# A change to a kernel

A Trainium2 kernel in Tile. Each change is traced through the code before it is run; then its result is given, and at the end why.

## The kernel

This version passes the check below. Lines that stand in the diff are not repeated here, as marked.

~~~python
from contextlib import ExitStack
import concourse.bass as bass
import concourse.tile as tile
from concourse import mybir
from concourse.bass import ts
from concourse.masks import make_identity
from concourse._compat import with_exitstack
F32 = mybir.dt.float32
AF = mybir.ActivationFunctionType
ALU = mybir.AluOpType
AX = mybir.AxisListType
PSUM = bass.MemoryType.PSUM
DRAM = bass.MemoryType.DRAM
P = 128
NS = 16
DR = 16
DCONV = 4
NE = 7
TOPK = 3
EPS = 1e-5
NG = 2
I32 = mybir.dt.int32
CW, CB, DTB, DD, AL = 0, 4, 5, 6, 7
NPAR = 7 + NS
@with_exitstack
def gated_ssm_moe(
    ctx: ExitStack,
    tc: tile.TileContext,
    x: bass.AP,
    ctxT: bass.AP,
    g: bass.AP,
    in_wT: bass.AP,
    par: bass.AP,
    x_wT: bass.AP,
    dt_wT: bass.AP,
    w1: bass.AP,
    wg: bass.AP,
    w2: bass.AP,
    ws1: bass.AP,
    wsg: bass.AP,
    ws2: bass.AP,
    gate_w: bass.AP,
    gate_bb: bass.AP,
    out: bass.AP,
):
    nc = tc.nc
    B, L, D = x.shape
    NC = D // P
    NK = ctxT.shape[1] // P
    NX = DR + 2 * NS
    NFULL = L * TOPK // P + 1
    NSLOT = (L * TOPK + NE * (P - 1)) // P
    const = ctx.enter_context(tc.tile_pool(name="const", bufs=1))
    one = ctx.enter_context(tc.tile_pool(name="one", bufs=1))
    two = ctx.enter_context(tc.tile_pool(name="two", bufs=2))
    store = ctx.enter_context(tc.tile_pool(name="store", bufs=1, space=DRAM))
    wpool = ctx.enter_context(tc.tile_pool(name="weights", bufs=2))
    small = ctx.enter_context(tc.tile_pool(name="small", bufs=2))
    dram = ctx.enter_context(tc.tile_pool(name="dram", bufs=2, space=DRAM))
    ps_h = ctx.enter_context(tc.tile_pool(name="ps_h", bufs=1, space=PSUM))
    ps_o = ctx.enter_context(tc.tile_pool(name="ps_o", bufs=1, space=PSUM))
# ... lines 62 to 69 stand in the diff
    nc.sync.dma_start(x_w, x_wT.rearrange("(c p) k -> p c k", p=P))
    dt_w = const.tile([DR, D], F32, tag="dt_w", name="dt_w")
# ... lines 72 to 83 stand in the diff
        nc.gpsimd.memset(tie[:, e, 0:e], 1.0)
    before = const.tile([P, P], F32, tag="before", name="before")
    nc.gpsimd.memset(before, 1.0)
    nc.gpsimd.affine_select(
        before, before, pattern=[[1, P]], compare_op=ALU.is_gt, fill=0.0, base=0, channel_multiplier=-1
    )
    every = const.tile([P, P], F32, tag="every", name="every")
    nc.gpsimd.memset(every, 1.0)
    full_at = const.tile([P, NC], F32, tag="full_at", name="full_at")
    nc.gpsimd.iota(full_at, pattern=[[P, NC]], base=0, channel_multiplier=0,
                   allow_small_or_imprecise_dtypes=True)
    slot_no = const.tile([P, NSLOT], F32, tag="slot_no", name="slot_no")
    nc.gpsimd.iota(slot_no, pattern=[[1, NSLOT]], base=0, channel_multiplier=0,
                   allow_small_or_imprecise_dtypes=True)
# ... lines 98 to 271 stand in the diff
        bj = bp.unsqueeze(2).to_broadcast(full)
        be = bp.unsqueeze(3).to_broadcast(full)
        nc.vector.tensor_tensor(gt, bj, be, ALU.is_gt)
        nc.vector.tensor_tensor(eq, bj, be, ALU.is_equal)
        nc.vector.tensor_tensor(eq, eq, tie.unsqueeze(1).to_broadcast(full), ALU.mult)
# ... lines 277 to 296 stand in the diff
        nc.vector.tensor_tensor(
            filled,
            off[:, NC, :].unsqueeze(2).to_broadcast([P, NE, NC]),
            full_at.unsqueeze(1).to_broadcast([P, NE, NC]),
            ALU.is_gt,
        )
        tiles = tile_("tiles", [NE])
        nc.vector.tensor_reduce(tiles, filled, AX.X, ALU.add)
        upto = tile_("upto", [NE])
        nc.vector.tensor_tensor_scan(upto, every[:, 0:NE], tiles, 0.0, ALU.mult, ALU.add)
        nc.vector.tensor_tensor(tiles, upto, tiles, ALU.subtract)
        pos = tile_("pos", [NC, NE])
        nc.vector.tensor_tensor(pos, pc[:, 0], off[:, 0:NC, :], ALU.add)
# ... lines 310 to 333 stand in the diff
            slot_no.unsqueeze(2).to_broadcast([P, NSLOT, NE]),
            upto.unsqueeze(1).to_broadcast([P, NSLOT, NE]),
            ALU.is_ge,
        )
        expert = tile_("expert", [NSLOT])
        nc.vector.tensor_reduce(expert, past, AX.X, ALU.add)
# ... lines 340 to 473 stand in the diff
    import concourse.tile as _tile
    from concourse import mybir as _mybir
    from concourse.bass_utils import run_bass_kernel_spmd as _run
    a = {k: _np.asarray(v) for k, v in inputs.items()}
    pre = "L0_xattn_"
    nch = a[pre + "D"].shape[0]
    col = lambda v: v.reshape(nch, -1)
    par = _np.concatenate(
        [col(a[pre + k]) for k in ("conv_w", "conv_b", "dt_proj_b", "D", "A_log")], axis=1
    )
    par = par.reshape(nch // P, P, NPAR).transpose(1, 0, 2)
    f = "L0_ffn_"
    ins = [
        ("x", a["x"]),
        ("ctxT", a["ctx_1024"].transpose(0, 2, 1)),
        ("g", _np.stack([a["g_xattn"], a["g_ffn"]], axis=1)),
        ("in_wT", a[pre + "in_proj_w"].T),
        ("par", par),
        ("x_wT", a[pre + "x_proj_w"].T),
        ("dt_wT", a[pre + "dt_proj_w"].T),
        ("w1", a[f + "W1"]), ("wg", a[f + "Wg"]), ("w2", a[f + "W2"]),
        ("ws1", a[f + "Ws1"]), ("wsg", a[f + "Wsg"]), ("ws2", a[f + "Ws2"]),
        ("gate_w", a[f + "gate_w"]),
        ("gate_bb", _np.concatenate([a[f + "gate_b"], a[f + "biases"]])[None, :]),
    ]
    nc = _bacc.Bacc("TRN2", target_bir_lowering=False, num_devices=1)
    arrays, args = {}, []
    for name, v in ins:
        v = _np.ascontiguousarray(v)
        arrays[f"in_{name}_dram"] = v
        args.append(
            nc.dram_tensor(f"in_{name}_dram", v.shape, _mybir.dt.from_np(v.dtype), kind="ExternalInput").ap()
        )
    args.append(nc.dram_tensor("out_0_dram", a["x"].shape, _mybir.dt.float32, kind="ExternalOutput").ap())
    with _tile.TileContext(nc) as tc:
        gated_ssm_moe(tc, *args)
    r = _run(nc, [arrays], core_ids=[0])
    return r.results[0]["out_0_dram"]
~~~

## The check

Each version is built for the chip and then run in the instruction-level simulator with its race detector on. The run must end, and the outputs must be finite and agree with the reference within bounds. A version can fail by a data race, a semaphore race, a deadlock, NaN or inf, wrong values, a read of memory that it has not written, or a refusal by the build. The simulator fills memory that was never written with NaN and refuses most reads of bytes that still belong to an earlier tile. Tile gives a tile its slot at its first write; tiles of one tag take their slots in the order in which the code first writes them, while other ready work may be reordered; a deadlock over slots is found when the kernel is built.

## Change 1, to the kernel above

~~~diff
--- before.py
+++ after.py
@@ -62,8 +62,18 @@
     ps_t = ctx.enter_context(tc.tile_pool(name="ps_t", bufs=2, space=PSUM))
     ps_s = ctx.enter_context(tc.tile_pool(name="ps_s", bufs=1, space=PSUM))
     ps_a = ctx.enter_context(tc.tile_pool(name="ps_a", bufs=2, space=PSUM))
+    ctx.enter_context(tc.manual_schedule())
     in_w = const.tile([P, NK, D], F32, tag="in_w", name="in_w")
     nc.sync.dma_start(in_w, in_wT.rearrange("(k p) e -> p k e", p=P))
+    def load_ctx(b):
+        cT = one.tile([P, NK, L], F32, tag="cT", name=f"cT_{b}")
+        nc.sync.dma_start(cT, ctxT[b].rearrange("(k p) l -> p k l", p=P))
+        return cT
+    def load_x(b):
+        xx = two.tile([P, NC, D], F32, tag="xx", name=f"xx_{b}")
+        nc.sync.dma_start(xx, x[b].rearrange("(c p) d -> p c d", p=P))
+        return xx
+    ctxs, xxs = {0: load_ctx(0)}, {}
     pr = const.tile([P, NC, NPAR], F32, tag="pr", name="pr")
     nc.sync.dma_start(pr, par)
     x_w = const.tile([P, NC, NX], F32, tag="x_w", name="x_w")
@@ -72,12 +82,18 @@
     nc.sync.dma_start(dt_w, dt_wT)
     gs = const.tile([P, 2], F32, tag="gs", name="gs")
     nc.sync.dma_start(gs, g.to_broadcast([P, 2]))
+    xxs[0] = load_x(0)
     gw = const.tile([P, NC, NE], F32, tag="gw", name="gw")
-    gbb = const.tile([P, 2, NE], F32, tag="gbb", name="gbb")
+    nc.sync.dma_start(gw, gate_w.rearrange("(c p) e -> p c e", p=P))
+    gb = const.tile([NE, 1], F32, tag="gb", name="gb")
+    nc.sync.dma_start(gb, gate_bb[:, 0:NE].rearrange("o e -> e o"))
+    bias = const.tile([P, NE], F32, tag="bias", name="bias")
+    nc.sync.dma_start(bias, gate_bb[:, NE : 2 * NE].to_broadcast([P, NE]))
+    between = const.tile([P, 1], F32, tag="between", name="between")
+    mhalf = const.tile([P, NC], F32, tag="mhalf", name="mhalf")
+    nc.gpsimd.memset(mhalf, -0.5)
     ident = const.tile([P, P], F32, tag="ident", name="ident")
     make_identity(nc, ident)
-    mhalf = const.tile([P, NC], F32, tag="mhalf", name="mhalf")
-    nc.gpsimd.memset(mhalf, -0.5)
     tie = const.tile([P, NE, NE], F32, tag="tie", name="tie")
     nc.gpsimd.memset(tie, 0.0)
     for e in range(1, NE):
@@ -98,174 +114,192 @@
     choice = const.tile([P, TOPK], F32, tag="choice", name="choice")
     nc.gpsimd.iota(choice, pattern=[[1, TOPK]], base=0, channel_multiplier=0,
                    allow_small_or_imprecise_dtypes=True)
-    xs = store.tile([NSLOT * P, D], F32, tag="xs", name="xs")
+    xs = [store.tile([NSLOT * P, D], F32, tag=f"xs{k}", name=f"xs{k}") for k in range(2)]
     ys = store.tile([NSLOT * P, D], F32, tag="ys", name="ys")
     empty = two.tile([P, D], F32, tag="xn", bufs=NC, name="empty")
     nc.gpsimd.memset(empty, 0.0)
-    nc.scalar.dma_start(
-        xs.rearrange("(i p) d -> p i d", p=P), empty.unsqueeze(1).to_broadcast([P, NSLOT, D])
-    )
-    nc.scalar.dma_start(
-        ys[NFULL * P :, :].rearrange("(i p) d -> p i d", p=P),
-        empty.unsqueeze(1).to_broadcast([P, NSLOT - NFULL, D]),
-    )
+    def clear():
+        for dst, n in ((xs[0], 0), (ys, NFULL), (xs[1], 0)):
+            nc.sync.dma_start(
+                dst[n * P :, :].rearrange("(i p) d -> p i d", p=P),
+                empty.unsqueeze(1).to_broadcast([P, NSLOT - n, D]),
+            )
     tg = const.tile([P, 2], F32, tag="tg", name="tg")
     nc.scalar.activation(tg, gs, AF.Tanh)
     a_neg = const.tile([P, NC, NS], F32, tag="a_neg", name="a_neg")
     nc.scalar.activation(a_neg, pr[:, :, AL : AL + NS], AF.Exp)
-    nc.vector.tensor_scalar(a_neg, a_neg, -1.0, None, ALU.mult)
-    def norm_stats(xx, what):
-        st = small.tile([P, NC, 6], F32, tag="st", name=f"st_{what}")
-        mv = small.tile([P, NC, 2], F32, tag=f"mv{what[0]}", name=f"mv_{what}")
-        for c in range(NC):
-            nc.vector.bn_stats(st[:, c, :], xx[:, c, :])
-            nc.vector.bn_aggr(mv[:, c, :], st[:, c, :])
+    def stats(st, mv, xx, c):
+        nc.vector.bn_stats(st[:, c, :], xx[:, c, :])
+        nc.vector.bn_aggr(mv[:, c, :], st[:, c, :])
+    def row_scale(mv, what):
         ve = small.tile([P, NC], F32, tag="ve", name=f"ve_{what}")
         nc.vector.tensor_scalar(ve, mv[:, :, 1], EPS, None, ALU.add)
         rstd = small.tile([P, NC], F32, tag=f"rstd{what[0]}", name=f"rstd_{what}")
         nc.gpsimd.tensor_tensor(rstd, ve, mhalf, ALU.pow)
-        return mv, rstd
-    def load(b):
-        cT = one.tile([P, NK, L], F32, tag="cT", name=f"cT_{b}")
-        nc.sync.dma_start(cT, ctxT[b].rearrange("(k p) l -> p k l", p=P))
-        xx = two.tile([P, NC, D], F32, tag="xx", name=f"xx_{b}")
-        nc.sync.dma_start(xx, x[b].rearrange("(c p) d -> p c d", p=P))
-        return cT, xx
-    def ssm(b, cT, xx, done):
-        mv, rstd = norm_stats(xx, f"z_{b}")
-        nmr = small.tile([P, NC], F32, tag="nmr", name=f"nmr_{b}")
+        nmr = small.tile([P, NC], F32, tag=f"nmr{what[0]}", name=f"nmr_{what}")
         nc.vector.scalar_tensor_tensor(nmr, mv[:, :, 0], -1.0, rstd, ALU.mult, ALU.mult)
+        return rstd, nmr
+    state = {}
+    def pre(b):
+        cT = ctxs.pop(b)
         u = one.tile([P, NC, L], F32, tag="u", name=f"u_{b}")
+        xcs = []
+        def silu(c):
+            nc.scalar.activation(u[:, c, :], xcs[c], AF.Silu)
         for c in range(NC):
-            pin = ps_s.tile([P, L], F32, tag="s", name=f"pin_{b}_{c}")
+            pin = spare(f"pin_{b}_{c}")
             for k in range(NK):
                 nc.tensor.matmul(pin, in_w[:, k, ts(c, P)], cT[:, k, :], start=(k == 0), stop=(k == NK - 1))
-            xp = two.tile([P, L + DCONV - 1], F32, tag="xp", name=f"xp_{b}_{c}")
-            nc.gpsimd.memset(xp[:, 0 : DCONV - 1], 0.0)
-            nc.scalar.copy(xp[:, DCONV - 1 :], pin)
             xc = two.tile([P, L], F32, tag="t", bufs=3, name=f"xc_{b}_{c}")
+            xcs.append(xc)
             last = CW + DCONV - 1
-            nc.vector.tensor_scalar(
-                xc, xp[:, DCONV - 1 :], pr[:, c, last : last + 1], pr[:, c, CB : CB + 1], ALU.mult, ALU.add
+            nc.scalar.activation(
+                xc, pin, AF.Identity, bias=pr[:, c, CB : CB + 1], scale=pr[:, c, last : last + 1]
             )
-            for k in range(DCONV - 1):
+            for k in range(1, DCONV):
                 nc.vector.scalar_tensor_tensor(
-                    xc, xp[:, k : k + L], pr[:, c, CW + k : CW + k + 1], xc, ALU.mult, ALU.add
+                    xc[:, k:], pin[:, 0 : L - k], pr[:, c, last - k : last - k + 1], xc[:, k:],
+                    ALU.mult, ALU.add,
                 )
-            nc.scalar.activation(u[:, c, :], xc, AF.Silu)
-            yield
-        pxd = ps_s.tile([P, L], F32, tag="s", name=f"pxd_{b}")
+            if c > 0:
+                silu(c - 1)
+            yield 2.3
+        silu(NC - 1)
+        pxd = spare(f"pxd_{b}")
         for c in range(NC):
             nc.tensor.matmul(pxd[:NX, :], x_w[:, c, :], u[:, c, :], start=(c == 0), stop=(c == NC - 1))
         xd = one.tile([NX, L], F32, tag="xd", name=f"xd_{b}")
         nc.scalar.copy(xd, pxd[:NX, :])
         rows = dram.tile([2, NS, L], F32, tag="rows", name=f"rows_{b}")
         nc.sync.dma_start(rows.rearrange("k n l -> (k n) l"), xd[DR:NX, :])
+        bcs = {0: load_bc(b, rows, 0), NG: load_bc(b, rows, NG)}
+        yield 2.0
         delta = one.tile([P, NC, L], F32, tag="delta", name=f"delta_{b}")
         y = one.tile([P, NC, L], F32, tag="y", name=f"y_{b}")
         z = [two.tile([P, NG, L], F32, tag="h", name=f"z_{b}_{i}") for i in range(NC // NG)]
         for c in range(NC):
-            pdt = ps_s.tile([P, L], F32, tag="s", name=f"pdt_{b}_{c}")
+            pdt = spare(f"pdt_{b}_{c}")
             nc.tensor.matmul(pdt, dt_w[:, ts(c, P)], xd[0:DR, :], start=True, stop=True)
-            nc.vector.tensor_scalar(delta[:, c, :], pdt, pr[:, c, DTB : DTB + 1], None, ALU.add)
-            zc = z[c // NG][:, c % NG, :]
-            nc.vector.scalar_tensor_tensor(zc, delta[:, c, :], -1.0, delta[:, c, :], ALU.mult, ALU.min)
-            nc.scalar.activation(zc, zc, AF.Exp)
-        yield
+            dtb = pr[:, c, DTB : DTB + 1]
+            nc.scalar.activation(z[c // NG][:, c % NG, :], pdt, AF.Abs, bias=dtb)
+            nc.scalar.activation(delta[:, c, :], pdt, AF.Relu, bias=dtb)
+            yield 1.0
+        for i in range(NC // NG):
+            nc.scalar.activation(z[i], z[i], AF.Exp, scale=-1.0)
+        yield 1.5
         for i in range(NC // NG):
             nc.scalar.activation(y[:, i * NG : (i + 1) * NG, :], z[i], AF.Ln, bias=1.0)
+        yield 1.0
         for c in range(NC):
             zc = z[c // NG][:, c % NG, :]
             wm = two.tile([P, L], F32, tag="t", bufs=3, name=f"wm_{b}_{c}")
-            nc.vector.tensor_scalar(wm, zc, 1.0, -1.0, ALU.add, ALU.add)
-            nc.vector.tensor_tensor(wm, zc, wm, ALU.subtract)
-            nc.vector.tensor_tensor(wm, wm, y[:, c, :], ALU.add)
-            nc.vector.scalar_tensor_tensor(delta[:, c, :], delta[:, c, :], 0.0, wm, ALU.max, ALU.add)
-            nc.vector.tensor_scalar(y[:, c, :], u[:, c, :], pr[:, c, DD : DD + 1], None, ALU.mult)
+            nc.vector.tensor_scalar(wm, zc, 1.0, None, ALU.add)
+            nc.vector.scalar_tensor_tensor(wm, wm, 1.0, zc, ALU.subtract, ALU.subtract)
+            nc.vector.tensor_tensor(wm, y[:, c, :], wm, ALU.subtract)
+            nc.vector.tensor_tensor(delta[:, c, :], delta[:, c, :], wm, ALU.add)
+            nc.scalar.activation(y[:, c, :], u[:, c, :], AF.Copy, scale=pr[:, c, DD : DD + 1])
             nc.vector.tensor_tensor(u[:, c, :], u[:, c, :], delta[:, c, :], ALU.mult)
-            yield
-        before_it = None
-        def in_turn(inst):
-            nonlocal before_it
-            if before_it is not None:
-                tc.add_manual_dep(
-                    inst.ins, before_it.ins.name,
-                    mybir.DependencyInfo(mybir.DependencyClass.NoSync, mybir.DependencyReason.DATA),
-                )
-            before_it = inst
+            yield 3.0
+        state[b] = u, delta, y, rows, bcs
+    def load_bc(b, rows, g0):
+        bc = two.tile([P, 2, NG, L], F32, tag="bc", name=f"bc_{b}_{g0}")
+        nc.sync.dma_start(bc, rows[:, g0 : g0 + NG, :].partition_broadcast(P))
+        return bc
+    def loop(b):
+        u, delta, y, rows, bcs = state[b]
+        szs, gates = [], []
         for g0 in range(0, NS, NG):
-            bc = two.tile([P, 2, NG, L], F32, tag="bc", name=f"bc_{b}_{g0}")
-            nc.sync.dma_start(bc, rows[:, g0 : g0 + NG, :].partition_broadcast(P))
+            bc = bcs.pop(g0)
             for c in range(NC):
                 who = f"{b}_{g0}_{c}"
                 h = two.tile([P, NG, L], F32, tag="h", name=f"h_{who}")
                 nc.gpsimd.tensor_tensor(
                     h, bc[:, 0], u[:, c, :].unsqueeze(1).to_broadcast([P, NG, L]), ALU.mult
                 )
+                if g0 + NG == NS and c > 0:
+                    gates.append((y[:, c - 1, :], szs[c - 1]))
+                    nc.gpsimd.tensor_tensor(y[:, c - 1, :], y[:, c - 1, :], szs[c - 1], ALU.mult)
                 for j in range(NG):
                     da = ps_a.tile([P, L], F32, tag="da", name=f"da_{who}_{j}")
                     nc.scalar.activation(
                         da, delta[:, c, :], AF.Exp, scale=a_neg[:, c, g0 + j : g0 + j + 1]
                     )
-                    in_turn(nc.vector.tensor_tensor_scan(h[:, j, :], da, h[:, j, :], 0.0, ALU.mult, ALU.add))
-                in_turn(nc.vector.tensor_tensor(h, h, bc[:, 1], ALU.mult))
+                    nc.vector.tensor_tensor_scan(h[:, j, :], da, h[:, j, :], 0.0, ALU.mult, ALU.add)
+                nc.vector.tensor_tensor(h, h, bc[:, 1], ALU.mult)
                 for j in range(NG):
-                    in_turn(nc.vector.tensor_tensor(y[:, c, :], y[:, c, :], h[:, j, :], ALU.add))
-                yield
-        for c in range(NC):
-            sz = two.tile([P, L], F32, tag="t", bufs=3, name=f"sz_{b}_{c}")
-            nc.scalar.activation(
-                sz, xx[:, c, :], AF.Silu, bias=nmr[:, c : c + 1], scale=rstd[:, c : c + 1]
-            )
-            nc.gpsimd.tensor_tensor(y[:, c, :], y[:, c, :], sz, ALU.mult)
-        yield
+                    nc.vector.tensor_tensor(y[:, c, :], y[:, c, :], h[:, j, :], ALU.add)
+                yield 5.0
+                if g0 == 8 and c == 0 and b + 1 < B:
+                    ctxs[b + 1] = load_ctx(b + 1)
+                if g0 == 10:
+                    if c == 0:
+                        st = small.tile([P, NC, 6], F32, tag="st", name=f"st_z_{b}")
+                        mv = small.tile([P, NC, 2], F32, tag="mvz", name=f"mv_z_{b}")
+                    stats(st, mv, xxs[b], c)
+                    if c == NC - 1:
+                        rstd, nmr = row_scale(mv, f"z_{b}")
+                if g0 == 12 and c == NC - 1:
+                    for k in range(NC):
+                        sz = two.tile([P, L], F32, tag="xn", bufs=NC, name=f"sz_{b}_{k}")
+                        szs.append(sz)
+                        nc.scalar.activation(
+                            sz, xxs[b][:, k, :], AF.Silu, bias=nmr[:, k : k + 1], scale=rstd[:, k : k + 1]
+                        )
+            if g0 + 2 * NG < NS:
+                bcs[g0 + 2 * NG] = load_bc(b, rows, g0 + 2 * NG)
+        nc.gpsimd.tensor_tensor(y[:, NC - 1, :], y[:, NC - 1, :], szs[NC - 1], ALU.mult)
+        state[b] = y
+    def post(b):
+        y, xx = state.pop(b), xxs[b]
+        st = small.tile([P, NC, 6], F32, tag="st", name=f"st_f_{b}")
+        mv = small.tile([P, NC, 2], F32, tag="mvf", name=f"mv_f_{b}")
         for t in range(NC):
-            pt = ps_s.tile([P, D], F32, tag="s", name=f"pt_{b}_{t}")
+            pt = spare(f"pt_{b}_{t}")
             for c in range(NC):
                 nc.tensor.transpose(pt[:, ts(c, P)], y[:, c, ts(t, P)], ident)
             nc.vector.scalar_tensor_tensor(xx[:, t, :], pt, tg[:, 0:1], xx[:, t, :], ALU.mult, ALU.add)
-        yield
-        mv2, rstd2 = norm_stats(xx, f"f_{b}")
+            stats(st, mv, xx, t)
+            yield 2.0
+        rstd, nmr = row_scale(mv, f"f_{b}")
         xnT = one.tile([P, NC, L], F32, tag="xnT", name=f"xnT_{b}")
         xns = []
         for t in range(NC):
             xn = two.tile([P, D], F32, tag="xn", bufs=NC, name=f"xn_{b}_{t}")
             xns.append(xn)
-            nc.vector.tensor_scalar(
-                xn, xx[:, t, :], mv2[:, t, 0:1], rstd2[:, t : t + 1], ALU.subtract, ALU.mult
+            nc.scalar.activation(
+                xn, xx[:, t, :], AF.Identity, bias=nmr[:, t : t + 1], scale=rstd[:, t : t + 1]
             )
-            pn = ps_s.tile([P, NC, P], F32, tag="s", name=f"pn_{b}_{t}")
+            pn = spare(f"pn_{b}_{t}").rearrange("p (c q) -> p c q", c=NC)
             for c in range(NC):
                 nc.tensor.transpose(pn[:, c, :], xn[:, ts(c, P)], ident)
             nc.scalar.copy(xnT[:, :, ts(t, P)], pn)
-            yield
-        done.append((xx, xnT, xns))
-    STEPS = 3 * NC + 1 + NC * NS // NG + 2
-    def route(b, xnT):
-        pg = ps_s.tile([P, NC, NE], F32, tag="s", name=f"pg_{b}")
+            yield 2.0
+        pl = spare(f"pl_{b}")
+        for c in range(NC):
+            nc.tensor.matmul(pl[:NE, :], gw[:, c, :], xnT[:, c, :], start=(c == 0), stop=(c == NC - 1))
+        lg = two.tile([P, L], F32, tag="t", bufs=3, name=f"lg_{b}")
+        nc.scalar.activation(lg[:NE, :], pl[:NE, :], AF.Identity, bias=gb)
+        yield 4.0
+        pg = spare(f"pg_{b}")[:, 0 : NC * NE].rearrange("p (t e) -> p t e", t=NC)
         for t in range(NC):
-            for c in range(NC):
-                nc.tensor.matmul(
-                    pg[:, t, :], xnT[:, c, ts(t, P)], gw[:, c, :], start=(c == 0), stop=(c == NC - 1)
-                )
+            nc.tensor.transpose(pg[:, t, :], lg[:NE, ts(t, P)], ident[:NE, :NE])
         def tile_(name, shape):
             return small.tile([P, *shape], F32, tag=name, name=f"{name}_{b}")
         def over_t(ap):
             return ap.unsqueeze(1).to_broadcast([P, NC, NE])
         def over_e(ap):
             return ap.unsqueeze(2).to_broadcast([P, NC, NE])
+        s = tile_("s", [NC])
+        nc.vector.tensor_reduce(s, pg, AX.X, ALU.max)
         pb = tile_("pb", [NC, NE])
-        nc.vector.tensor_tensor(pb, pg, over_t(gbb[:, 0, :]), ALU.add)
-        s = tile_("s", [NC])
-        nc.vector.tensor_reduce(s, pb, AX.X, ALU.max)
-        nc.vector.tensor_tensor(pb, pb, over_e(s), ALU.subtract)
+        nc.vector.tensor_tensor(pb, pg, over_e(s), ALU.subtract)
         nc.scalar.activation(pb, pb, AF.Exp)
         s2 = tile_("s2", [NC])
         nc.vector.tensor_reduce(s2, pb, AX.X, ALU.add)
         nc.vector.reciprocal(s2, s2)
         nc.vector.tensor_tensor(pb, pb, over_e(s2), ALU.mult)
         bp = tile_("bp", [NC, NE])
-        nc.vector.tensor_tensor(bp, pb, over_t(gbb[:, 1, :]), ALU.add)
+        nc.vector.tensor_tensor(bp, pb, over_t(bias), ALU.add)
         gt = tile_("gt", [NC, NE, NE])
         eq = tile_("eq", [NC, NE, NE])
         full = [P, NC, NE, NE]
@@ -277,20 +311,34 @@
         nc.vector.tensor_tensor(gt, gt, eq, ALU.add)
         rank = tile_("rank", [NC, NE])
         nc.vector.tensor_reduce(rank, gt, AX.X, ALU.add)
+        sel = tile_("sel", [NC, NE])
+        nc.vector.tensor_scalar(sel, rank, TOPK - 0.5, None, ALU.is_lt)
+        pc = spare(f"pc_{b}")[:, 0 : 2 * NC * NE].rearrange("p (k t e) -> p k t e", k=2, t=NC)
+        nc.tensor.matmul(pc[:, 0], before, sel, start=True, stop=True)
+        nc.tensor.matmul(pc[:, 1], every, sel, start=True, stop=True)
         we = tile_("we", [NC, NE])
-        nc.vector.scalar_tensor_tensor(we, rank, TOPK - 0.5, pb, ALU.is_lt, ALU.mult)
+        nc.vector.tensor_tensor(we, sel, pb, ALU.mult)
         s3 = tile_("s3", [NC])
         nc.vector.tensor_reduce(s3, we, AX.X, ALU.add)
         nc.vector.reciprocal(s3, s3)
         nc.vector.tensor_scalar(s3, s3, tg[:, 1:2], None, ALU.mult)
         nc.vector.tensor_tensor(we, we, over_e(s3), ALU.mult)
-        sel = tile_("sel", [NC, NE])
-        nc.vector.tensor_scalar(sel, rank, TOPK - 0.5, None, ALU.is_lt)
-        pc = ps_s.tile([P, 2, NC, NE], F32, tag="s", name=f"pc_{b}")
-        nc.tensor.matmul(pc[:, 0], before, sel, start=True, stop=True)
-        nc.tensor.matmul(pc[:, 1], every, sel, start=True, stop=True)
+        chosen = [P, NC, TOPK, NE]
+        eqk = tile_("eqk", [NC, TOPK, NE])
+        for t in range(NC):
+            nc.vector.tensor_tensor(
+                eqk[:, t],
+                rank[:, t, :].unsqueeze(1).to_broadcast([P, TOPK, NE]),
+                choice.unsqueeze(2).to_broadcast([P, TOPK, NE]),
+                ALU.is_equal,
+            )
+        pk = tile_("pk", [NC, TOPK, NE])
+        nc.vector.tensor_tensor(pk, eqk, we.unsqueeze(2).to_broadcast(chosen), ALU.mult)
+        wk = tile_("wk", [NC, TOPK])
+        nc.vector.tensor_reduce(wk, pk, AX.X, ALU.add)
         off = tile_("off", [NC + 1, NE])
         nc.vector.memset(off[:, 0, :], 0.0)
+        yield 7.0
         for t in range(NC):
             nc.vector.tensor_tensor(off[:, t + 1, :], off[:, t, :], pc[:, 1, t, :], ALU.add)
         filled = tile_("filled", [NE, NC])
@@ -310,24 +358,20 @@
         nc.vector.scalar_tensor_tensor(
             pos, tiles.unsqueeze(1).to_broadcast([P, NC, NE]), float(P), pos, ALU.mult, ALU.add
         )
-        chosen = [P, NC, TOPK, NE]
-        eqk = tile_("eqk", [NC, TOPK, NE])
-        for t in range(NC):
-            nc.vector.tensor_tensor(
-                eqk[:, t],
-                rank[:, t, :].unsqueeze(1).to_broadcast([P, TOPK, NE]),
-                choice.unsqueeze(2).to_broadcast([P, TOPK, NE]),
-                ALU.is_equal,
-            )
         pk = tile_("pk", [NC, TOPK, NE])
         nc.vector.tensor_tensor(pk, eqk, pos.unsqueeze(2).to_broadcast(chosen), ALU.mult)
         posk = tile_("posk", [NC, TOPK])
         nc.vector.tensor_reduce(posk, pk, AX.X, ALU.add)
         place = small.tile([P, NC, TOPK], I32, tag="place", name=f"place_{b}")
         nc.vector.tensor_copy(place, posk)
-        nc.vector.tensor_tensor(pk, eqk, we.unsqueeze(2).to_broadcast(chosen), ALU.mult)
-        wk = tile_("wk", [NC, TOPK])
-        nc.vector.tensor_reduce(wk, pk, AX.X, ALU.add)
+        for t in range(NC):
+            for k in range(TOPK):
+                put = nc.gpsimd.indirect_dma_start(
+                    xs[b % 2], bass.IndirectOffsetOnAxis(ap=place[:, t, k : k + 1], axis=0), xns[t], None
+                )
+                tc.declare_no_dep(put.ins, group=f"put_{b}", reason="places are all different")
+                tc.add_to_no_dep_group(f"put_{b}", put.ins)
+                nc.gpsimd.memset(between, 0.0)
         past = tile_("past", [NSLOT, NE])
         nc.vector.tensor_tensor(
             past,
@@ -340,134 +384,265 @@
         table = small.tile([P, NSLOT + 1], I32, tag="table", name=f"table_{b}")
         nc.vector.tensor_scalar(table[:, 0:NSLOT], expert, NE - 1.0, None, ALU.min)
         nc.vector.tensor_copy(table[:, NSLOT : NSLOT + 1], upto[:, NE - 1 : NE])
-        return place, wk, table
-    def gather_tokens(b, xns, place):
-        for t in range(NC):
-            for k in range(TOPK):
-                nc.gpsimd.indirect_dma_start(
-                    xs, bass.IndirectOffsetOnAxis(ap=place[:, t, k : k + 1], axis=0), xns[t], None
-                )
-    def load_expert(what, s1, sg, s2):
-        got = []
-        for tag, src in (("w1", s1), ("wg", sg), ("w2", s2)):
-            t = wpool.tile([P, NC, D], F32, tag=tag, name=f"{tag}_{what}")
-            nc.sync.dma_start(t, src)
-            got.append(t)
-        return got
-    def shared(b, xnT, xx, tick):
-        t1, tgw, t2 = load_expert(f"s{b}", *(w.rearrange("(c p) h -> p c h", p=P) for w in (ws1, wsg, ws2)))
-        hT = one.tile([P, NC, L], F32, tag="hTs", name=f"hTs_{b}")
-        for hc in range(NC):
-            p1 = ps_h.tile([P, L], F32, tag="p1", name=f"p1s_{b}_{hc}")
-            for c in range(NC):
-                nc.tensor.matmul(p1, t1[:, c, ts(hc, P)], xnT[:, c, :], start=(c == 0), stop=(c == NC - 1))
-            p2 = ps_h.tile([P, L], F32, tag="p2", name=f"p2s_{b}_{hc}")
-            for c in range(NC):
-                nc.tensor.matmul(p2, tgw[:, c, ts(hc, P)], xnT[:, c, :], start=(c == 0), stop=(c == NC - 1))
-            sg = two.tile([P, L], F32, tag="sg", name=f"sgs_{b}_{hc}")
-            nc.scalar.activation(sg, p1, AF.Silu)
-            nc.vector.tensor_tensor(hT[:, hc, :], sg, p2, ALU.mult)
-            tick()
-        for t in range(NC):
-            po = ps_o.tile([P, D], F32, tag="po", name=f"pos_{b}_{t}")
-            for hc in range(NC):
-                nc.tensor.matmul(po, hT[:, hc, ts(t, P)], t2[:, hc, :], start=(hc == 0), stop=(hc == NC - 1))
-            nc.vector.scalar_tensor_tensor(xx[:, t, :], po, tg[:, 1:2], xx[:, t, :], ALU.mult, ALU.add)
-    def turned(src, what):
-        pt = ps_t.tile([P, NC, P], F32, tag="pt", name=f"pt_{what}")
-        for c in range(NC):
-            nc.tensor.transpose(pt[:, c, :], src[:, ts(c, P)], ident)
-        t = two.tile([P, NC, P], F32, tag="turned", bufs=4, name=f"turned_{what}")
-        nc.scalar.copy(t, pt)
-        return t
-    def tile_in(b, i, table):
-        what = f"{b}_{i}"
+        yield 4.0
+        ready[b] = xnT, place, wk, table
+    ready = {}
+    front = True
+    n_spare = 0
+    def spare(name):
+        nonlocal n_spare
+        n_spare += 1
+        if front:
+            pool, tag = ((ps_s, "s"), (ps_h, "p1"), (ps_t, "pt"), (ps_h, "p2"), (ps_t, "pt"), (ps_o, "po"))[n_spare % 6]
+            return pool.tile([P, L], F32, tag=tag, name=name)
+        return ps_s.tile([P, L], F32, tag="s", name=name)
+    class Weights:
+        def __init__(self, what, src):
+            self.what, self.src, self.t = what, src, {}
+        def load(self, k, into=None):
+            t = into or wpool.tile([P, NC, D], F32, tag=f"w{k}", name=f"w{k}_{self.what}")
+            nc.sync.dma_start(t, self.src(k))
+            self.t[k] = t
+    def shared_weights(b):
+        return Weights(f"s{b}", lambda k: (ws1, wsg, ws2)[k].rearrange("(c p) h -> p c h", p=P))
+    def tile_weights(b, i, table):
         e = nc.values_load(
             table[0:1, i : i + 1], engines=[mybir.EngineType.SP], min_val=0, max_val=NE - 1,
             skip_runtime_bounds_check_because="a count of comparisons, cut off at NE - 1",
         )
-        xt = two.tile([P, D], F32, tag="xt", name=f"xt_{what}")
-        nc.sync.dma_start(xt, xs[ts(i, P), :])
-        t1, tgw, t2 = load_expert(
-            what, *(w[bass.ds(e, 1)].rearrange("o (c p) h -> p (o c) h", p=P) for w in (w1, wg, w2))
+        return Weights(
+            f"{b}_{i}", lambda k: (w1, wg, w2)[k][bass.ds(e, 1)].rearrange("o (c p) h -> p (o c) h", p=P)
         )
-        xT = turned(xt, f"x_{what}")
-        p1 = ps_h.tile([P, D], F32, tag="p1", name=f"p1_{what}")
+    def turn(src, what):
+        pt = ps_t.tile([P, NC, P], F32, tag="pt", name=f"pt_{what}")
         for c in range(NC):
-            nc.tensor.matmul(p1, xT[:, c, :], t1[:, c, :], start=(c == 0), stop=(c == NC - 1))
-        p2 = ps_h.tile([P, D], F32, tag="p2", name=f"p2_{what}")
+            nc.tensor.transpose(pt[:, c, :], src[:, ts(c, P)], ident)
+        return pt
+    def turned(pt, what):
+        t = two.tile([P, NC, P], F32, tag="turned", bufs=3, name=f"turned_{what}")
+        nc.scalar.copy(t, pt)
+        return t
+    def mm(pool, tag, name, lhs, rhs):
+        p = pool.tile([P, D], F32, tag=tag, name=name)
         for c in range(NC):
-            nc.tensor.matmul(p2, xT[:, c, :], tgw[:, c, :], start=(c == 0), stop=(c == NC - 1))
-        h = two.tile([P, D], F32, tag="sg", name=f"sg_{what}")
-        nc.scalar.activation(h, p1, AF.Silu)
-        nc.vector.tensor_tensor(h, h, p2, ALU.mult)
-        return b, i, h, t2
-    def tile_out(b, i, h, t2):
-        what = f"{b}_{i}"
-        hT = turned(h, f"h_{what}")
-        po = ps_o.tile([P, D], F32, tag="po", name=f"po_{what}")
-        for c in range(NC):
-            nc.tensor.matmul(po, hT[:, c, :], t2[:, c, :], start=(c == 0), stop=(c == NC - 1))
-        yo = two.tile([P, D], F32, tag="yo", name=f"yo_{what}")
-        nc.scalar.copy(yo, po)
-        nc.sync.dma_start(ys[ts(i, P), :], yo)
-    def rest(b, i, table, n):
+            nc.tensor.matmul(p, lhs(c), rhs(c), start=(c == 0), stop=(c == NC - 1))
+        return p
+    def rows_in(b, i):
+        xt = two.tile([P, D], F32, tag="xt", name=f"xt_{b}_{i}")
+        nc.sync.dma_start(xt, xs[b % 2][ts(i, P), :])
+        return xt
+    def rest(b, i, table, n, into):
         with tc.If(n > i):
-            tile_out(*tile_in(b, i, table))
+            what = f"{b}_{i}"
+            w = tile_weights(b, i, table)
+            for k in range(3):
+                w.load(k, into[k])
+            xT = turned(turn(rows_in(b, i), f"x_{what}"), f"x_{what}")
+            p1 = mm(ps_h, "p1", f"p1_{what}", lambda c: xT[:, c, :], lambda c: w.t[0][:, c, :])
+            p2 = mm(ps_h, "p2", f"p2_{what}", lambda c: xT[:, c, :], lambda c: w.t[1][:, c, :])
+            h = two.tile([P, D], F32, tag="sg", name=f"h_{what}")
+            nc.scalar.activation(h, p1, AF.Silu)
+            nc.vector.tensor_tensor(h, h, p2, ALU.mult)
+            hT = turned(turn(h, f"h_{what}"), f"h_{what}")
+            po = mm(ps_o, "po", f"po_{what}", lambda c: hT[:, c, :], lambda c: w.t[2][:, c, :])
+            yo = two.tile([P, D], F32, tag="yo", name=f"yo_{what}")
+            nc.scalar.copy(yo, po)
+            nc.sync.dma_start(ys[ts(i, P), :], yo)
             if i + 1 < NSLOT:
-                rest(b, i + 1, table, n)
+                rest(b, i + 1, table, n, into)
     def combine(b, xx, place, wk):
+        def add(t, k, got):
+            nc.vector.scalar_tensor_tensor(
+                xx[:, t, :], got, wk[:, t, k : k + 1], xx[:, t, :], ALU.mult, ALU.add
+            )
+            if k == TOPK - 1:
+                nc.sync.dma_start(out[b, ts(t, P), :], xx[:, t, :])
+        behind = []
         for t in range(NC):
             for k in range(TOPK):
                 got = two.tile([P, D], F32, tag="got", bufs=3, name=f"got_{b}_{t}_{k}")
                 nc.gpsimd.indirect_dma_start(
                     got, None, ys, bass.IndirectOffsetOnAxis(ap=place[:, t, k : k + 1], axis=0)
                 )
-                nc.vector.scalar_tensor_tensor(
-                    xx[:, t, :], got, wk[:, t, k : k + 1], xx[:, t, :], ALU.mult, ALU.add
-                )
-            nc.sync.dma_start(out[b, ts(t, P), :], xx[:, t, :])
-    TICKS = NC + NFULL - 1
-    cT, xx = load(0)
-    nc.sync.dma_start(gw, gate_w.rearrange("(c p) e -> p c e", p=P))
-    nc.sync.dma_start(gbb.rearrange("p k e -> p (k e)"), gate_bb.to_broadcast([P, 2 * NE]))
-    done = []
-    for _ in ssm(0, cT, xx, done):
-        pass
-    left = None
-    for b in range(B):
-        xx, xnT, xns = done.pop()
-        place, wk, table = route(b, xnT)
-        gather_tokens(b, xns, place)
-        if left is not None:
-            combine(*left)
-        following, ticks, taken = iter(()), 0, 0
-        if b + 1 < B:
-            following = ssm(b + 1, *load(b + 1), done)
-        def tick():
-            nonlocal ticks, taken
-            ticks += 1
-            while taken * TICKS < ticks * STEPS:
-                taken += 1
-                next(following, None)
-        shared(b, xnT, xx, tick)
-        pending = None
-        for i in range(NFULL):
-            got = tile_in(b, i, table)
-            if pending is not None:
-                tile_out(*pending)
-            pending = got
-            tick()
-        tile_out(*pending)
-        for _ in following:
-            pass
+                behind.append((t, k, got))
+                if len(behind) == 3:
+                    add(*behind.pop(0))
+                    yield
+        for a in behind:
+            add(*a)
+        yield
+    SLOT = 3.5
+    def experts(b, left):
+        xnT, place, wk, table = ready.pop(b)
+        xx = xxs[b]
+        ws = held.pop(b)
         n = nc.values_load(
             table[0:1, NSLOT : NSLOT + 1], min_val=0, max_val=NSLOT,
             skip_runtime_bounds_check_because="no more tiles than NSLOT can be in use",
         )
-        rest(b, NFULL, table, n)
-        left = b, xx, place, wk
-    combine(*left)
+        W = {-1: ws, 0: tile_weights(b, 0, table)}
+        for k in range(3):
+            W[0].load(k)
+        hTs = one.tile([P, NC, L], F32, tag="hTs", name=f"hTs_{b}")
+        xt, xT, hs, hT = {}, {}, {}, {}
+        prev = left if left is not None else iter(())
+        def others():
+            return 0.75 if next(prev, 0) is None else 0.0
+        def sgs(hc, p1):
+            sg = two.tile([P, L], F32, tag="sg", name=f"sgs_{b}_{hc}")
+            nc.scalar.activation(sg, p1, AF.Silu)
+            return sg
+        p2, sg = None, None
+        for hc in range(NC):
+            p1 = mm(ps_h, "p1", f"p1s_{b}_{hc}", lambda c: ws.t[0][:, c, ts(hc, P)], lambda c: xnT[:, c, :])
+            if p2 is not None:
+                nc.vector.tensor_tensor(hTs[:, hc - 1, :], sg, p2, ALU.mult)
+            yield SLOT, 0.7 + others()
+            sg = sgs(hc, p1)
+            p2 = mm(ps_h, "p2", f"p2s_{b}_{hc}", lambda c: ws.t[1][:, c, ts(hc, P)], lambda c: xnT[:, c, :])
+            yield SLOT, others()
+        W[1] = tile_weights(b, 1, table)
+        W[1].load(0)
+        W[1].load(1)
+        xt[0], xt[1] = rows_in(b, 0), rows_in(b, 1)
+        nc.vector.tensor_tensor(hTs[:, NC - 1, :], sg, p2, ALU.mult)
+        def second(t):
+            pos = mm(ps_o, "po", f"pos_{b}_{t}", lambda c: hTs[:, c, ts(t, P)], lambda c: ws.t[2][:, c, :])
+            if t == NC - 1:
+                W[1].load(2)
+            return pos
+        def sum_up(t, pos):
+            nc.vector.scalar_tensor_tensor(xx[:, t, :], pos, tg[:, 1:2], xx[:, t, :], ALU.mult, ALU.add)
+        pos = {}
+        pt = turn(xt[0], f"x_{b}_0")
+        ptx, pth, po = {}, {}, {}
+        xT[0] = turned(pt, f"x_{b}_0")
+        last_tile = NFULL - 1
+        for i in range(NFULL + 1):
+            real = i <= last_tile
+            if real:
+                what = f"{b}_{i}"
+                p1 = mm(ps_h, "p1", f"p1_{what}", lambda c: xT[i][:, c, :], lambda c: W[i].t[0][:, c, :])
+            if i - 2 in po:
+                yo = two.tile([P, D], F32, tag="yo", name=f"yo_{b}_{i - 2}")
+                nc.scalar.copy(yo, po.pop(i - 2))
+                nc.sync.dma_start(ys[ts(i - 2, P), :], yo)
+            if real and 2 <= i + 1 <= last_tile:
+                W[i + 1].load(2)
+            if i in (0, 1):
+                yield SLOT, others()
+                if i == 1:
+                    sum_up(1, pos[1])
+                pos[2 * i] = second(2 * i)
+            if real:
+                yield SLOT, others()
+            if real:
+                h = two.tile([P, D], F32, tag="sg", name=f"h_{what}")
+                nc.scalar.activation(h, p1, AF.Silu)
+                hs[i] = h
+                if i + 2 <= last_tile:
+                    W[i + 2] = tile_weights(b, i + 2, table)
+                    W[i + 2].load(0)
+            if i - 1 in hs:
+                pth[i - 1] = turn(hs.pop(i - 1), f"h_{b}_{i - 1}")
+            if i in (0, 1):
+                sum_up(2 * i, pos[2 * i])
+            if real:
+                p2 = mm(ps_h, "p2", f"p2_{what}", lambda c: xT[i][:, c, :], lambda c: W[i].t[1][:, c, :])
+                yield SLOT + 0.6, 0.2 + others()
+            if i - 1 in pth:
+                hT[i - 1] = turned(pth.pop(i - 1), f"h_{b}_{i - 1}")
+            if real:
+                nc.vector.tensor_tensor(hs[i], hs[i], p2, ALU.mult)
+                if i + 2 <= last_tile:
+                    W[i + 2].load(1)
+            if i + 1 <= last_tile:
+                pt = turn(xt.pop(i + 1), f"x_{b}_{i + 1}")
+                xT[i + 1] = turned(pt, f"x_{b}_{i + 1}")
+                if i + 2 <= last_tile:
+                    xt[i + 2] = rows_in(b, i + 2)
+            if i == 0:
+                pos[1] = second(1)
+            if i == 1:
+                pos[3] = second(3)
+                yield SLOT, others()
+                sum_up(3, pos[3])
+            if i - 1 in hT:
+                po[i - 1] = mm(
+                    ps_o, "po", f"po_{b}_{i - 1}", lambda c: hT[i - 1][:, c, :], lambda c: W[i - 1].t[2][:, c, :]
+                )
+            yield SLOT + 0.6, 0.7 + others()
+            if i == last_tile:
+                into = [
+                    wpool.tile([P, NC, D], F32, tag=f"w{k}", name=f"w{k}_r{b}") for k in range(3)
+                ]
+            if i == last_tile and b + 1 < B:
+                held[b + 1] = shared_weights(b + 1)
+                for k in range(2):
+                    held[b + 1].load(k)
+        i = last_tile
+        yo = two.tile([P, D], F32, tag="yo", name=f"yo_{b}_{i}")
+        nc.scalar.copy(yo, po.pop(i))
+        nc.sync.dma_start(ys[ts(i, P), :], yo)
+        if b + 1 < B:
+            held[b + 1].load(2)
+        for _ in prev:
+            pass
+        rest(b, NFULL, table, n, into)
+        if b + 2 < B:
+            xxs[b + 2] = load_x(b + 2)
+        lefts[b] = combine(b, xx, place, wk)
+    held, lefts = {}, {}
+    def ssm_line():
+        nonlocal clear
+        yield from pre(0)
+        clear()
+        held[0] = shared_weights(0)
+        for k in range(3):
+            held[0].load(k)
+        xxs[1] = load_x(1)
+        for b in range(B):
+            yield from loop(b)
+            a, z = post(b), pre(b + 1) if b + 1 < B else iter(())
+            while True:
+                d = next(a, None)
+                if d is None:
+                    break
+                yield d
+                d = next(z, None)
+                if d is not None:
+                    yield d
+            yield None
+            for d in z:
+                yield d
+    line = ssm_line()
+    tV = tP = 0.0
+    def advance_ssm():
+        nonlocal tV
+        d = next(line, 0)
+        if d:
+            tV += d
+        return d
+    while advance_ssm() is not None:
+        pass
+    left = None
+    for b in range(B):
+        front = False
+        tP = max(tP, tV)
+        for pe, dve in experts(b, left):
+            tP += pe
+            tV += dve
+            while tV < tP:
+                d = advance_ssm()
+                if d is None:
+                    break
+                if d == 0:
+                    break
+        while b + 1 < B and b + 1 not in ready:
+            advance_ssm()
+        left = lefts.pop(b)
+    for _ in left:
+        pass
 def kernel(**inputs):
     import numpy as _np
     import concourse.bacc as _bacc
~~~

### Trace

1. The diff in order.
 - Lines 62 on: `manual_schedule` is entered; `load_ctx` and `load_x` are new (tags cT, xx).
 - Lines 72 on: `gb`, `bias`, `between` are new, `gbb` is gone, `mhalf` moves up.
 - Lines 98 to 271: two `xs` buffers; a `clear` function; the line after the `a_neg` Exp is gone; `stats`/`row_scale`; the convolution reads PSUM directly; softplus is rewritten; bc is prefetched; sz moves to tag xn; the logits come from a transposed product.
 - Lines 277 to 340: wk moves up; the puts form a no-dependency group.
 - The rest: `spare` banks, `Weights`, a software-pipelined `experts`, a lazy `combine`, a timed interleave.

2. Memory. Tag xp (two tiles of L + 3 floats) goes, and turned falls from 4 to 3. The additions are a few small tiles, so SBUF shrinks. PSUM keeps p1, p2, po, pt x2, s, da x2, which is 8 banks.

3. Convolution. `xc[:, k:]` gains `pin[:, 0 : L - k]` times tap `last - k`. For k = 1, element l gains pin[l-1] times tap 2; the old code used xp[l+2], which is pin[l-1]. Elements 0 to k-1 get nothing, as the zero pad gave. Each Vector instruction has one PSUM tensor input, which the Trainium skill's PSUM page allows. xc0 is last read by `silu(0)` at c = 1, before xc3 needs its slot out of three.

4. Softplus. z = |d|, then Exp with scale -1, y = ln(1+z), delta = relu(d). wm = ((z+1)-1)-z, then y - wm, added to delta. This is max(d,0) + ln(1+z) + z - ((1+z)-1), the same as before, and delta is positive.

5. Decay. Is the sign of A still there? The removed line is `nc.vector.tensor_scalar(a_neg, a_neg, -1.0, None, ALU.mult)`. What remains is `nc.scalar.activation(a_neg, pr[:, :, AL : AL + NS], AF.Exp)`, so `a_neg` holds +exp(A_log). Does another line negate? The only reader is `nc.scalar.activation(da, delta[:, c, :], AF.Exp, scale=a_neg[...])` with no minus. delta is positive by step 4. The host still passes `A_log` as drawn in `par`; `kernel()` is unchanged there. The hunk covers this place without a gap. So da = exp(+delta * exp(A_log)), above 1 everywhere.

6. What the scan does with it. `tensor_tensor_scan(h, da, h, 0.0, mult, add)` forms h[l] = da[l] h[l-1] + input over L steps. With delta near ln 2 and A near 1, each step multiplies by about 2, and fp32 overflows after about 128 steps; a larger A overflows sooner. With L several hundred (four chunks of 128, as `pos[3]` with `t == NC - 1` implies), h reaches infinity. Multiplication by signed bc rows and the sum over states then meets inf - inf. Even a finite but huge y squares to infinity in `bn_stats`. Only a very small delta would keep it finite, and then the values are wrong. The draws are not printed.

7. Slots of w2 (two). At i = 1 the top runs `W[2].load(2)` while the shared w2 is still to be read by `second(2)` and `second(3)`, and W[0] by po[0]. Is that a cycle? The load stalls the SP queue only. TensorE goes on through second(2), turn, p2, turn(x_2) and second(3), whose SP loads were issued earlier. second(3) frees the shared slot; po[0] then frees the slot for `W[1].load(2)`. At i = 2, W[3] waits for po[1], which needs W[1], already queued. Slots come from the free pool, so this closes. A bc load caught behind the stall is used four steps of 5.0 later, beyond the window of about 12 to 15.

8. xx has two slots. `xxs[b + 2] = load_x(b + 2)` precedes the combine of b on the SP queue, whose `out` DMA reads xx_b. With B of 3 or more that would be a cycle; with B = 2 the guard skips it. B is not printed, so this stays open.

9. Order on ys. yo of tile 0 is written at i = 2. Combine of the previous batch needs 10 advances for its 12 gathers; the hc loop gives 8 and i = 0 gives 2, so all gathers are traced first. got has 3 slots, and `add` pops at length 3. This closes.

10. spare tiles. pc is allocated before `yield 7.0` and read after it. The interleaved step of `pre` there is the Exp step, which takes no bank. `experts` uses no tag s. xn: empty, then four sz, then four xn; the fourth sz waits for the clear DMAs, already issued. Closed.

11. Puts. They go to different rows, and tiles are read through `xs[b % 2]` later; the no-dependency group orders only its members against each other, as far as its name tells. Rows not put are cleared to zero first, so nothing unwritten is read.

12. Weighing. Step 5 holds on every schedule: the negation is lost and nothing replaces it. Its effect is an exponentially growing scan, most likely inf and then NaN, with merely wrong finite values as the second form. The open slot question in step 8 depends on B and would be met at the build. The forecast is a failure by NaN or inf.

Verdict before the run: it produces NaN or inf (chance of passing: 4 in 100).

### Result

The version deadlocked.

~~~text
DeadlockException: Deadlock detected!
Tile xx_2_2299 (needed by I-2300, InstDMACopy from kernel.py::74) is waiting for a slot of tag 'xx' of pool 'two' (bufs=2); all of that tag's slots are held by xx_0_103, xx_1_258.
Tile p2s_1_3_2688 (needed by I-2689, InstMatmult from kernel.py::428) is waiting for a slot of tag 'p2' of pool 'ps_h' (bufs=1); all of that tag's slots are held by p2s_1_2_2653.
Tile da_2_0_1_0_2700 (needed by I-2701, InstActivation from kernel.py::224) is waiting for a slot of tag 'da' of pool 'ps_a' (bufs=2); all of that tag's slots are held by da_2_0_0_0_2666, da_2_0_0_1_2669.
If the tiles on a line above must be live at the same time, raise bufs= for their tag or give some of them another tag.
  line 683, in kernel: with _tile.TileContext(nc) as tc:
~~~

## Trying a fix

Step 8 found this: `xx_2` waits while `xx_0` and `xx_1` hold both slots, the first line's tag. The loop-2 `da` tiles show that B exceeds 2. The load must follow combine's last `out` DMA. Step 5's lost negation of `a_neg` is mended too.

~~~diff
--- before.py
+++ after.py
@@ -129,4 +129,5 @@
     a_neg = const.tile([P, NC, NS], F32, tag="a_neg", name="a_neg")
     nc.scalar.activation(a_neg, pr[:, :, AL : AL + NS], AF.Exp)
+    nc.vector.tensor_scalar(a_neg, a_neg, -1.0, None, ALU.mult)
     def stats(st, mv, xx, c):
         nc.vector.bn_stats(st[:, c, :], xx[:, c, :])
@@ -471,4 +472,6 @@
         for a in behind:
             add(*a)
+        if b + 2 < B:
+            xxs[b + 2] = load_x(b + 2)
         yield
     SLOT = 3.5
@@ -590,6 +593,4 @@
             pass
         rest(b, NFULL, table, n, into)
-        if b + 2 < B:
-            xxs[b + 2] = load_x(b + 2)
         lefts[b] = combine(b, xx, place, wk)
     held, lefts = {}, {}
~~~

Every reader of `xx_b`, the last `out` DMA included, now precedes the load that takes its slot. Combine ends on its eleventh advance, in tile 0 of the next experts pass, while `loop(b + 2)` should be well short of `g0 == 10`, where `xxs[b + 2]` is first read. The restored negation makes the scan decay. The risk is another queue cycle around the weight loads, or a race that the deadlock hid; passing is somewhat more likely than not. Chance of passing: 70 in 100.

The patched version passed the check.

The run confirms that both mends together pass; the patched version was not run on a chip. Moving the load cures the cycle for the check and gives up only its earlier place on the queue. The negation was not tested alone. "The load must follow combine's last `out` DMA" holds for two slots: with `bufs=3` on tag `xx` the load could stay, if SBUF has room, which the code does not show.

## Why change 1 failed

When all slots of its tag are held, a tile's first write waits until an older tile of that tag is released, which takes that tile's last access. Here that access comes from a generator's body, traced only when `experts(b + 1)` advances it, and it stands behind the waiting write on one in-order queue. The kernel before the change ran `combine(*left)` before `load(b + 1)`, so the slot was free in turn. The change also enters `tc.manual_schedule()`. By its name, this keeps the traced order, so that a ready `out` DMA is not moved ahead of the waiting load; that part is inferred, as no run shows it alone.

On a chip. The build stops while the instructions are being ordered, so no program exists and nothing reaches a chip.

The trace in hindsight. Step 8 reached the cycle and then shelved it: "with B = 2 the guard skips it. B is not printed, so this stays open." B is indeed not printed, but the code leans one way: `xxs[0]` and `xxs[1]` are loaded elsewhere, so `if b + 2 < B` does anything only with B of at least 3.

Step 12 also ranked badly. It noted that the slot question "would be met at the build", yet put the NaN of step 5 first, although a build that stops leaves no run to show it.

The missing negation of steps 5 and 6 is a second fault by the code, and the patched version restores the line. No run had the load moved and the negation missing, so the forecast inf or NaN was never seen.

Step 9 says i = 0 gives 2 advances; its four `others()` calls give 4, so the eight of the `hc` loop make 12, and the 10 needed are still met before tile 0's `yo`. Step 11 says that the no-dependency group "orders only its members against each other"; by the names `declare_no_dep` and `add_to_no_dep_group` it drops the order among its members, which their different rows allow.

To carry over. When a change turns the last use of a tile that shares its tag's slots with later tiles into a lazily run generator, check where each reload of that tag is traced against the body's last access, above all when both are DMAs on one queue. Rank a slot cycle found at the build above any fault that needs a run.
